# A change to a kernel

A Trainium2 kernel in raw Bass. Each change is traced through the code before it is run; then its result is given, and at the end why.

## The inputs

From the reference program:

~~~python
kernel_name = 'mk_seq_postln_d1_jaxref_r4_79ec0b'
_drawn_inputs = setup_inputs
def setup_inputs(seed: int=0):
    np.random.seed(seed)
    _w = jnp.asarray
    def _L0_attn_setup():
        import jax, jax.numpy as jnp
        import numpy as np
        H = 16
        DK = 128
        DV = 128
        M = 64
        EPS = 1e-05
        CLAMP = 32.0
        ROPE_BASE = 10000.0
        def _rope(x, cos, sin):
            x1, x2 = jnp.split(x, 2, axis=-1)
            return jnp.concatenate([x1 * cos - x2 * sin, x2 * cos + x1 * sin], axis=-1)
        key = jax.random.key(seed)
        ks = jax.random.split(key, 9)
        B, T, D = (1, 512, 512)
        sc = 0.02
        return {'hidden_states': jax.random.normal(ks[0], (B, T, D), jnp.float32), 'Wq': jax.random.normal(ks[1], (H * DK, D), jnp.float32) * sc, 'Wk': jax.random.normal(ks[2], (H * DK, D), jnp.float32) * sc, 'Wv': jax.random.normal(ks[3], (H * DV, D), jnp.float32) * sc, 'Wg': jax.random.normal(ks[4], (H * DV, D), jnp.float32) * sc, 'Wo': jax.random.normal(ks[5], (D, H * DV), jnp.float32) * sc, 'Ws1': jax.random.normal(ks[6], (16, D), jnp.float32) * sc, 'Ws2': jax.random.normal(ks[7], (H * M, 16), jnp.float32) * sc, 'bs2': jnp.zeros((H * M,), jnp.float32), 'g_norm_weight': jnp.ones((DV,), jnp.float32)}
    _L0_attn_in = _L0_attn_setup()
    def _L0_ffn_setup():
        import jax, jax.numpy as jnp
        import numpy as np
        key = jax.random.key(seed)
        k1, k2, k3, k4 = jax.random.split(key, 4)
        B, S, D_IN, D_OUT = (4, 1024, 512, 512)
        x = jax.random.normal(k1, (B, S, D_IN), dtype=jnp.float32)
        weight = jax.random.normal(k2, (D_OUT, D_IN), dtype=jnp.float32) * 0.02
        scale_weight = jax.random.uniform(k3, (D_OUT,), dtype=jnp.float32, minval=0.5, maxval=1.5)
        bias = jax.random.normal(k4, (D_OUT,), dtype=jnp.float32) * 0.02
        return {'x': x, 'weight': weight, 'scale_weight': scale_weight, 'bias': bias}
    _L0_ffn_in = _L0_ffn_setup()
    _d = {'L0_attn_hidden_states': _L0_attn_in['hidden_states'], 'L0_attn_Wq': _L0_attn_in['Wq'], 'L0_attn_Wk': _L0_attn_in['Wk'], 'L0_attn_Wv': _L0_attn_in['Wv'], 'L0_attn_Wg': _L0_attn_in['Wg'], 'L0_attn_Wo': _L0_attn_in['Wo'], 'L0_attn_Ws1': _L0_attn_in['Ws1'], 'L0_attn_Ws2': _L0_attn_in['Ws2'], 'L0_attn_bs2': _L0_attn_in['bs2'], 'L0_attn_g_norm_weight': _L0_attn_in['g_norm_weight'], 'L0_ffn_weight': _L0_ffn_in['weight'], 'L0_ffn_scale_weight': _L0_ffn_in['scale_weight'], 'L0_ffn_bias': _L0_ffn_in['bias']}
    _x0 = _d['L0_attn_hidden_states']
    _d['L0_attn_hidden_states'] = jax.random.normal(jax.random.fold_in(jax.random.key(seed), 1), (4, 512, 512), dtype=_x0.dtype)
    del _x0
    return _d
def setup_inputs(seed=0):
    import zlib
    import numpy as np
    out = dict(_drawn_inputs(seed))
    spreads = {'L0_attn_bs2': (0.0, 0.8), 'L0_attn_g_norm_weight': (1.0, 0.2)}
    factors = {'L0_attn_Wq': 8.0,
     'L0_attn_Wk': 8.0,
     'L0_attn_Ws1': 8.0,
     'L0_attn_Ws2': 8.0,
     'L0_ffn_bias': 3.39}
    for name, (base, spread) in spreads.items():
        noise = np.random.default_rng([zlib.crc32(name.encode()), seed]).standard_normal(out[name].shape)
        drawn = base * np.exp(spread * noise) if base else spread * noise
        out[name] = jnp.asarray(drawn.astype(out[name].dtype))
    for name, factor in factors.items():
        out[name] = (out[name] * factor).astype(out[name].dtype)
    return out
~~~

## The kernel

This version passes the check below. Parts that the changes do not touch are left out, as marked.

~~~python
from contextlib import ExitStack
import concourse.bass as bass
from concourse import mybir
P = 128
BATCH, T, D = 4, 512, 512
HEADS, DK, DV, M = 16, 128, 128, 64
RANK = 16
HG = 4
GROUPS = HEADS // HG
CB = T // P
CHUNKS = BATCH * CB
STEPS = GROUPS * CHUNKS
KT = D // P
F = HG * DK
H = HG * M
CLAMP, EPS = 32.0, 1e-5
SCALE = DK ** -0.5
WQ, WK, WV, WG, WO = range(5)
# ... lines 19 to 23 left out
SMALL = {}
# ... lines 25 to 30 left out
def gated_slot_attention_block(nc, hs_cols, hs_rows, w_groups, ws1, small_in, ffn_w, ffn_scale, ffn_bias, out):
    with ExitStack() as ctx:
        def sb(name, cols, dt=F32):
            return ctx.enter_context(nc.sbuf_tensor(name, [P, cols], dt))
        def bank(name):
            return ctx.enter_context(nc.psum_tensor(name, [P, 512], F32))
# ... lines 37 to 42 stand in the diff
        w_raw = [sb(f"w_raw{s}", KT * F) for s in range(2)]
        ws2_part = sb("ws2_part", HEADS * M, F32R)
        wf_hi, wf_lo = w_hi[WQ], w_lo[WQ]
        small = sb("small_ops", SMALL_COLS)
        cos_t, sin_t, cos_q, sin_q, keep, ident, gn, one_row, u_of_own, u_of_hi, w_of_own, w_of_hi, ws2_raw = [small[:, a:b] for a, b in SMALL.values()]
# ... lines 48 to 54 left out
        masked, o_sq, kT = [sb(n, F)[:, :] for n in ("masked", "o_sq", "kT")]
        gate = [sb(f"gate{s}", F)[:, :] for s in range(2)]
        kv = [sb(f"kv{s}", 2 * F)[:, :] for s in range(2)]
        prob, okT, s_clip = [sb(n, H)[:, :] for n in ("prob", "okT", "s_clip")]
# ... lines 59 to 64 left out
        esT = sb("esT", H)
        enzT = sb("enzT", H)
        cumsT = [sb(f"cumsT{s}", H) for s in range(2)]
        ok_max, p_sum, sum_sq = sb("ok_max", HG), sb("p_sum", HG), sb("sum_sq", HG)
# ... lines 69 to 74 stand in the diff
        part = [sb(f"part{s}", D) for s in range(2)]
        bank_qv, bank_kg, bank_t, bank_a, bank_c, bank_e = [
            bank(n) for n in ("bank_qv", "bank_kg", "bank_t", "bank_a", "bank_c", "bank_e")]
        s1_acc = bank_e[:, H:2 * H]
        esT_acc = bank_e[:, 0:H]
        bank_wo = ctx.enter_context(nc.psum_tensor("bank_wo", [P, 1024], F32))
        bank_s, bank_o = bank_wo[:, 0:512], bank_wo[:, 512:1024]
# ... lines 82 to 84 left out
        def w2_of(h):
            start = 512 * (h % 2) + P * (h // 2)
            return bank_wo[:, start:start + P]
        def o_of(h):
            start = 512 * (h % 2) + H + P * (h // 2)
            return bank_wo[:, start:start + P]
        def okT_of(h):
            rows, at = slice(64 * (h % 2), 64 * (h % 2) + 64), H + P * (h // 2)
            return bank_wo[rows, at:at + P]
        def paired(bank_half):
            return bank_wo[:, :].rearrange("p (e k r x) -> p e k r x", e=2, k=2, x=P)[:, :, bank_half, :, :]
        def by_parity(ap):
            return ap.rearrange("p (r e x) -> p e r x", e=2, x=P)
# ... lines 98 to 112 left out
        part_in = [sem(f"part_in{s}") for s in range(2)]
# ... lines 114 to 116 left out
        stored = [sem(f"stored{s}") for s in range(2)]
        hs_in = [sem(f"hs_in{s}") for s in range(2)]
        w_in = [sem(f"w_in{s}") for s in range(2)]
        halves_set, ones_set, ws2_made = sem("halves_set"), sem("ones_set"), sem("ws2_made")
        u_mm, u_hi_made, u_made = sem("u_mm"), sem("u_hi_made"), sem("u_made")
        ws1_hi_made, ws1_lo_made = sem("ws1_hi_made"), sem("ws1_lo_made")
        hs_hi_made, hs_lo_made = sem("hs_hi_made"), sem("hs_lo_made")
        w_hi_made, w_lo_made, wk_lo_made, wo_hi_made, wo_lo_made = [
            sem(n) for n in ("w_hi_made", "w_lo_made", "wk_lo_made", "wo_hi_made", "wo_lo_made")]
        q_mm, k_mm, v_mm, g_mm, s_mm, out_mm = [sem(n) for n in ("q_mm", "k_mm", "v_mm", "g_mm", "s_mm", "out_mm")]
        a_mm, okT_mm, w2_mm, o_mm, states_mm, esT_mm = [
            sem(n) for n in ("a_mm", "okT_mm", "w2_mm", "o_mm", "states_mm", "esT_mm")]
        kT_mm, pT_mm, ok_mm, oT_mm, s1_mm = [sem(n) for n in ("kT_mm", "pT_mm", "ok_mm", "oT_mm", "s1_mm")]
        s1_made, k_states_made = sem("s1_made"), sem("k_states_made")
        q_turned, q_summed, k_turned, k_summed = [sem(n) for n in ("q_turned", "q_summed", "k_turned", "k_summed")]
        kT_made, v_made, states_made, a_masked, w2_masked = [
# ... lines 133 to 138 stand in the diff
            sem(n) for n in ("o_squared", "sq_summed", "eps_scaled", "var_made", "rms_made", "o_gated_made",
                             "o_norm_made")]
        oT_hi_made, oT_lo_made, part_made = sem("oT_hi_made"), sem("oT_lo_made"), sem("part_made")
        bias_in, wf_scaled_made, wf_hi_made, wf_lo_made = [
            sem(n) for n in ("bias_in", "wf_scaled_made", "wf_hi_made", "wf_lo_made")]
        x_in = [sem(f"x_in{s}") for s in range(LAST)]
        z_out = [sem(f"z_out{s}") for s in range(LAST)]
        norm_sems = [[sem(f"{name}_{what}_made") for what in
                      ("stats", "mean_var", "var_eps", "neg_mean", "rstd", "shift", "rows")]
                     for name in ("first", "second")]
# ... lines 149 to 156 stand in the diff
            return u * (CB - 1) + (c + 1)
        def all_steps_in_line(body):
            for u in range(GROUPS * BATCH):
                g, b = divmod(u, BATCH)
                last = b == BATCH - 1
                changes = last and g < GROUPS - 1
# ... lines 163 to 172 stand in the diff
                     [o_sq, o_gated[:, :], states[:, :], gate[1]]]
        def first_cols(k):
            return slice(F * k, F * k + F)
# ... lines 176 to 187 left out
        def has_low_rank(i):
            return i % 2 == 1 and i + 3 <= CHUNKS
        def hs_loaded(j):
# ... lines 191 to 196 stand in the diff
            return ap.unsqueeze(1).broadcast_to([P, n, ap.shape[1]])
        def over_columns(ap, n):
            return ap.unsqueeze(2).broadcast_to([P, ap.shape[1], n])
        def last_phase(eng, lag_max, tick, begin=LAST, before=LAST, after={}):
# ... lines 201 to 217 left out
        def _(sp):
            def load_hs(slot, chunk):
                sp.dma_start(hs_raw[slot][:, :], hs_cols[chunk]).then_inc(hs_in[slot], 16)
            def load_x(slot, row):
                sp.dma_start(part[slot][:, :], row).then_inc(part_in[slot], 16)
            def load_w(m, g):
                sp.dma_start(w_raw[SLOT[m]][:, :], w_groups[g, m]).then_inc(w_in[SLOT[m]], 16)
            def w_split(hi, lo):
                sp.wait_ge(w_hi_made, hi)
                sp.wait_ge(w_lo_made, lo)
# ... lines 228 to 236 left out
            sp.dma_start(ws1_raw[:, :], ws1).then_inc(ws1_in, 16)
            for k in range(KT):
                load_first(WV, k)
            sp.dma_start(small[:, TABLE_COLS:], small_in[:, TABLE_COLS:]).then_inc(ws2_in, 16)
# ... lines 241 to 243 left out
            sp.wait_ge(q_mm, 2)
            sp.wait_ge(u_mm, 2)
            sp.wait_ge(hs_lo_made, 2)
            load_hs(1, 3)
            sp.wait_ge(k_mm, 1)
            sp.wait_ge(first_lo_made, KT * WK + KT)
            load_w(WO, 0)
            sp.wait_ge(g_mm, 1)
            def load_row(j, s):
# ... lines 253 to 258 stand in the diff
                    sp.dma_start(scale_row[:, :], ffn_scale.partition_broadcast(P)).then_inc(scale_in, 16)
                if left == 1:
                    sp.wait_ge(wf_hi_made, 1)
                    sp.wait_ge(wf_lo_made, 1)
                    for j in range(LAST):
                        load_row(j, j)
                if not left:
                    sp.wait_ge(k_summed, STEPS)
                    sp.dma_start(bias_row[:, :], ffn_bias.partition_broadcast(P)).then_inc(bias_in, 16)
                i = done(u, c)
                if i + 4 <= STEPS:
                    sp.wait_ge(hs_hi_made, i + 2)
                    sp.wait_ge(hs_lo_made, i + 2)
                    load_hs(c % 2, (i + 3) % CHUNKS)
                if c == 0 and last:
                    load_w(WQ, g + 1)
# ... lines 275 to 298 stand in the diff
            all_steps_in_line(step)
            for j in range(LAST, 2 * LAST):
                row_free(j)
                load_row(j, j % LAST)
            sp.wait_ge(part_made, STEPS)
            sp.dma_start(x_dram[STEPS + CHUNKS], part[0][:, :]).then_inc(stored[0], 16)
            for s in range(2):
                sp.wait_ge(stored[s], 16 * LOOP_STORES[s])
# ... lines 307 to 310 left out
            for s in range(LAST):
                sp.wait_ge(z_out[s], 16 * CHUNKS // LAST)
# ... lines 313 to 334 left out
            def tick(t, s):
                j, slot, there = staged(t, s, 2)
                if there:
                    pool.wait_ge(norm_sems[FIRST][ROWS], j + 1)
                    pool.tensor_tensor(x1_bias[slot], x1[slot], bias_row[:, :], ALU.add).then_inc(biased_made, 1)
                for which, lag in ((FIRST, 0), (SECOND, 4)):
                    j, slot, there = staged(t, s, lag)
                    if there:
                        var_eps, rstd = norms[which][VAR_EPS][slot], norms[which][RSTD][slot]
                        pool.wait_ge(norm_sems[which][VAR_EPS], j + 1)
                        pool.tensor_tensor(rstd[:, :], var_eps[:, :], minus_half[:, 0:1], ALU.pow
                                           ).then_inc(norm_sems[which][RSTD], 1)
# ... lines 347 to 380 left out
        def _(act):
            def copy(dst, src, scale=1.0):
                return act.activation(dst, src, ACT.Copy, scale=scale)
# ... lines 384 to 398 left out
            def w_split(m, loads):
                act.wait_ge(w_in[SLOT[m]], 16 * loads)
                copy(w_hi[m][:, :], w_raw[SLOT[m]][:, :]).then_inc(w_hi_made, 1)
# ... lines 402 to 407 left out
            def from_bank(dst, src, wait, n, made):
                act.wait_ge(wait, n)
                copy(dst, src).then_inc(made, 1)
# ... lines 411 to 446 left out
            def tick(t, s, turn=True):
# ... lines 448 to 460 left out
            def step(u, g, b, c, last, left):
# ... lines 462 to 464 left out
                if c % 2 and i + 4 <= STEPS:
                    hs_split(i + 3)
                if not left:
# ... lines 468 to 477 stand in the diff
                if last and c == 3:
                    w_split(WG, next_raw_in(WG, g))
                if left == CB - 2:
                    act.wait_ge(wf_scaled_made, KT)
                    act.wait_ge(q_mm, STEPS)
                    copy(wf_hi[:, :], w_raw[1][:, :]).then_inc(wf_hi_made, 1)
                act.wait_ge(ok_shifted, i)
                act.activation(prob, prob, ACT.Exp).then_inc(prob_made, 1)
                if not left:
# ... lines 487 to 521 stand in the diff
        def _(dve):
            def minus_hi(dst, src, hi):
                return dve.tensor_tensor(dst, src, hi.bitcast(F32), ALU.subtract)
            def u_lo(n, chunks=1):
                dve.wait_ge(u_hi_made, 2 * n)
                cols = slice(0, P * chunks)
                dve.scalar_tensor_tensor(u_all[:, P * (n - chunks):P * n], u_rounded[:, cols].bitcast(F32), u_of_hi,
                                         u_scaled[:, cols], ALU.mult, ALU.add).then_inc(u_made, chunks)
            def ws2_lo(a, b, n):
                dve.wait_ge(ws2_made, n)
                dve.scalar_tensor_tensor(ws2_part[:, a:b], ws2_low[:, a:b].bitcast(F32), w_of_hi,
                                         ws2_raw[:, a:b], ALU.mult, ALU.add).then_inc(ws2_made, 1)
            def first_lo(m, begin=0, end=KT):
                for k in range(begin, end):
                    dve.wait_ge(first_hi_made, KT * m + k + 1)
                    minus_hi(w_lo[m][:, first_cols(k)], first_raw[m][k], w_hi[m][:, first_cols(k)]
                             ).then_inc(first_lo_made, 1)
# ... lines 539 to 568 left out
            def w_split(m, n):
                dve.wait_ge(w_hi_made, n)
                minus_hi(w_lo[m][:, :], w_raw[SLOT[m]][:, :], w_hi[m][:, :]).then_inc(w_lo_made, 1)
# ... lines 572 to 577 left out
            def lo(dst, src, hi, hi_made, n, made):
                dve.wait_ge(hi_made, n)
                minus_hi(dst, src, hi).then_inc(made, 1)
# ... lines 581 to 583 left out
            def make_gate(slot, n):
                dve.wait_ge(th_made, n)
                dve.scalar_tensor_tensor(gate[slot][:, :], gate[slot][:, :], 1.0, bank_kg[:, :], ALU.add, ALU.mult
                                         ).then_inc(gate_made, 1)
            def make_enz(slot, n, first):
                dve.wait_ge(esT_made, n)
                if first and n == 1:
                    dve.wait_ge(ones_set, 1)
                for r in range(2):
                    initial = 0.0 if first else cumsT[1 - slot][:, P * r + P - 1:P * r + P]
                    cols = slice(P * r, P * r + P)
                    dve.tensor_tensor_scan(cumsT[slot][:, cols], ones[:, :], esT[:, cols], initial, ALU.mult, ALU.add
                                           ).then_inc(cumsT_made, 1)
                dve.wait_ge(cumsT_made, 2 * n)
                dve.reciprocal(enzT[:, :], cumsT[slot][:, :])
            def mask_a(n):
# ... lines 600 to 605 stand in the diff
                                  keep.unsqueeze(1).unsqueeze(1).broadcast_to([P, 2, 2, P]), ALU.mult
                                  ).then_inc(w2_masked, 1)
            first_lo(WQ)
# ... lines 609 to 626 left out
            def scale_ffn():
                dve.wait_ge(w_in[1], 16 * FFN_RAW_IN)
                dve.wait_ge(scale_in, 16)
                for k in range(KT):
                    cols = slice(D * k, D * k + D)
                    dve.tensor_tensor(w_raw[1][:, cols], w_raw[1][:, cols], scale_row[:, :], ALU.mult
                                      ).then_inc(wf_scaled_made, 1)
            def split_ffn():
                dve.wait_ge(wf_hi_made, 1)
                minus_hi(wf_lo[:, :], w_raw[1][:, :], wf_hi[:, :]).then_inc(wf_lo_made, 1)
# ... lines 637 to 647 left out
            def x1T_split(j, slot):
                lo(x1T_lo[slot], banks_T[slot][:, :], x1T_hi[slot], x1T_hi_made, j + 1, x1T_lo_made)
            def tick(t, s, split=True):
# ... lines 651 to 655 left out
                if second[2]:
# ... lines 657 to 659 left out
                    dve.tensor_tensor(y_row[slot], banks_ffn[slot][:, :], x1_bias[slot], ALU.add).then_inc(y_made, 1)
# ... lines 661 to 671 left out
                        mean_var(which, slot)
                for which, (j, slot, there) in ((FIRST, first), (SECOND, second)):
                    if there:
# ... lines 675 to 680 stand in the diff
                    dve.wait_ge(k_summed, i)
                    rotate_q(i + 2, bank_qv)
                if not left:
# ... lines 684 to 691 stand in the diff
                    first_lo(WG, 0, 2)
                if last and c == 3:
                    w_split_half(WV, g * 4 + 3, 1)
# ... lines 695 to 699 left out
                if not left:
                    tick(2, 2, split=False)
                if left:
                    rotate_k((c + 1) % CB, n)
# ... lines 704 to 743 stand in the diff
                dve.wait_ge(sq_summed, i)
                dve.wait_ge(eps_scaled, i)
                dve.scalar_tensor_tensor(var[:, :], sum_sq[:, :], 4.0 / DV, eps_sum[:, :], ALU.mult, ALU.add
                                         ).then_inc(var_made, 1)
                if left:
# ... lines 749 to 764 stand in the diff
            tick(5, 1)
            last_part()
            last_phase(dve, 4, tick, begin=6, before=2 * LAST)
        @block.tensor
        def _(pe):
            def product(dst, lhs, rhs, start=True, stop=True, **kw):
                for n, (x, y) in enumerate(((lhs[0], rhs[0]), (lhs[0], rhs[1]), (lhs[1], rhs[0]))):
                    mm = pe.matmul(dst, x, y, start=start and n == 0, stop=stop and n == 2, **kw)
                return mm
            def cols(pair, a, n):
                return tuple(t[:, a:a + n] for t in pair)
# ... lines 776 to 778 left out
            def project_q(n, dst, k):
                pair, half = half_of(n)
                hi, lo = cols((hs_hi[pair % 2], hs_lo[pair % 2]), 2 * P * k, 2 * P)
                for x in range(2):
                    w_cols = slice(F * k + P * (2 * half + x), F * k + P * (2 * half + x) + P)
                    out_cols = dst[:, 2 * P * x:2 * P * x + 2 * P]
                    pe.matmul(out_cols, w_hi[WQ][:, w_cols], hi, start=k == 0 and x == 0, stop=False,
                              skip_group_check=True)
                    pe.matmul(out_cols, w_hi[WQ][:, w_cols], lo, start=False, stop=False, skip_group_check=True)
                    mm = pe.matmul(out_cols, w_lo[WQ][:, w_cols], hi, start=False, stop=k == KT - 1,
                                   skip_group_check=True)
                return mm
            def project(m, dst, j):
                for k in range(KT):
                    mm = product(dst[:, :], chunk_tile(j, k),
                                 cols((w_hi[m], w_lo[m]), F * k, F), start=k == 0, stop=k == KT - 1)
                return mm
            def transposes(src, n=HG, apart=P):
                for h in range(n):
                    mm = pe.transpose(bank_t[:, P * h:P * h + P], src[:, apart * h:apart * h + P], ident)
                return mm
            def w_ready(hi, lo):
                pe.wait_ge(w_hi_made, hi)
                pe.wait_ge(w_lo_made, lo)
            def turn_es(slot, n):
                pe.wait_ge(es_made, n)
                for r in range(2):
                    mm = pe.transpose(esT_acc[:, P * r:P * r + P], es[slot][:, P * r:P * r + P], ident)
                mm.then_inc(esT_mm, 1)
            def s2_of(h):
                at = 2 * P * (h // 2) + P
                return states[64 * (h % 2):64 * (h % 2) + 64, at:at + P]
# ... lines 811 to 813 left out
            def scores(n):
                pe.wait_ge(kT_made, n)
                pe.wait_ge(q_summed, 2 * ((n - 1) // 2) + 2)
                for h in range(HG):
                    mm = pe.matmul(bank_a[:, P * h:P * h + P], kT[:, P * h:P * h + P], qT_of(n, h),
                                   start=True, stop=True)
                mm.then_inc(a_mm, 1)
# ... lines 821 to 841 left out
            for k in range(KT):
                pe.wait_ge(first_in[WQ][k], 16)
                for e, hs in enumerate((hs_first, hs_raw[1])):
                    if k == 0 and e == 1:
                        pe.wait_ge(hs_in[1], hs_loaded(2))
                    for n, dst in ((1, bank_qv), (2, bank_a)):
                        for x in range(2):
                            head = slice(P * (2 * (n - 1) + x), P * (2 * (n - 1) + x) + P)
                            at = P * (2 * x + e)
# ... lines 851 to 854 left out
            first_project(WK, bank_kg).then_inc(k_mm, 1)
# ... lines 856 to 862 left out
            pe.wait_ge(ws2_made, 3)
            pe.wait_ge(u_made, 1)
            pe.matmul(slots_acc, u_all[:, 0:P], ws2_part[:, 0:H], start=True, stop=True).then_inc(s_mm, 1)
            pe.wait_ge(k_turned, 1)
            first_project(WG, bank_kg).then_inc(g_mm, 1)
            turn_es(0, 1)
            pe.wait_ge(k_summed, 1)
            transposes(kv[0], apart=2 * P).then_inc(kT_mm, 1)
            pe.wait_ge(q_turned, 2)
            scores(1)
            def ffn(j, slot):
                pe.wait_ge(x1T_lo_made, j + 1)
                for k in range(KT):
                    mm = product(banks_ffn[slot][:, :], cols((x1T_hi[slot], x1T_lo[slot]), P * k, P),
                                 cols((wf_hi, wf_lo), D * k, D), start=k == 0, stop=k == KT - 1)
                mm.then_inc(ffn_mm, 1)
            def turn_x1(j, slot):
                pe.wait_ge(norm_sems[FIRST][ROWS], j + 1)
                for k in range(KT):
                    mm = pe.transpose(banks_T[slot][:, P * k:P * k + P], x1[slot][:, P * k:P * k + P], ident)
                mm.then_inc(x1T_mm, 1)
            def tick(t, s):
                j, slot, there = staged(t, s, 2)
                if there:
                    ffn(j, slot)
                j, slot, there = staged(t, s, 0)
                if there:
                    turn_x1(j, slot)
            def step(u, g, b, c, last, left):
                i, n = done(u, c), done(u, c, 1)
                now, nxt = c % 2, (c + 1) % 2
# ... lines 894 to 918 left out
                for h in range(HG):
                    head = slice(P * h, P * h + P)
                    mm = pe.matmul(okT_of(h), es[now][:, M * h:M * h + M], masked[:, head], start=h < 2,
                                   stop=c == 0, skip_group_check=True)
                if c:
                    for h in range(HG):
# ... lines 925 to 933 stand in the diff
                if left:
                    pe.wait_ge(gate_made, i)
                    if last and c == CB - 1:
                        pe.wait_ge(wk_lo_made, g + 1)
                    if i == 1:
                        pe.wait_ge(first_lo_made, KT * WK + KT)
                    project(WK, bank_kg, n).then_inc(k_mm, 1)
# ... lines 941 to 949 left out
                if left:
                    if last and c == CB - 1:
                        pe.wait_ge(ws2_made, 6)
# ... lines 953 to 958 left out
                        pe.wait_ge(v_made, i)
                    if last and c == CB - 1:
                        w_ready(g * 4 + 3, g * 3 + 2)
# ... lines 962 to 1028 stand in the diff
            all_steps_in_line(step)
            ffn(1, 1)
            pe.wait_ge(o_gated_made, STEPS)
            turn_x1(3, 3)
            ffn(2, 2)
            pe.wait_ge(o_norm_made, STEPS)
            for h in range(HG):
                mm = pe.transpose(bank_o[:, P * h:P * h + P], o_gated[:, P * h:P * h + P], ident)
            mm.then_inc(oT_mm, 1)
            def last_out():
                pe.wait_ge(oT_lo_made, STEPS)
# ... lines 1040 to 1042 left out
                mm.then_inc(out_mm, 1)
# ... lines 1044 to 1065 left out
    row = np.arange(P)
# ... lines 1067 to 1075 left out
    at = np.arange(P)
# ... lines 1077 to 1109 left out
~~~

## The check

Each version is built for the chip and then run in the instruction-level simulator with its race detector on. The run must end, and the outputs must be finite and agree with the reference within bounds. A version can fail by a data race, a semaphore race, a deadlock, NaN or inf, wrong values, a read of memory that it has not written, or a refusal by the build. The simulator fills memory that was never written with NaN and refuses most reads of bytes that still belong to an earlier tile.

## Change 1, to the kernel above

~~~diff
--- before.py
+++ after.py
@@ -37,6 +37,7 @@
         def sem(name):
             return ctx.enter_context(nc.semaphore(name))
         x_dram = nc.dram_tensor("x_scratch", (1 + CHUNKS + STEPS, P, D), F32, kind="Internal").ap()
+        o_dram = nc.dram_tensor("o_scratch", (P, F), F32, kind="Internal").ap()
         w_hi = [sb(f"w_hi{m}", KT * F, F32R) for m in range(4)]
         w_lo = [sb(f"w_lo{m}", KT * F, F32R) for m in range(4)]
         wo_hi, wo_lo = sb("wo_hi", HG * D, F32R), sb("wo_lo", HG * D, F32R)
@@ -69,6 +70,7 @@
         eps_sum, var, rms = sb("eps_sum", HG), sb("var", HG), sb("rms", HG)
         pT, states, s1 = sb("pT", H), sb("states", 2 * H), sb("s1", H)
         o_gated = sb("o_gated", F)
+        o_blocks, oT_raw = sb("o_blocks", F), sb("oT_raw", F)
         oT = sb("oT", 2 * F, F32R)
         oT_hi, oT_lo = oT[:, 0:F], oT[:, F:2 * F]
         ws2_low = oT
@@ -133,6 +135,7 @@
             sem(n) for n in ("kT_made", "v_made", "states_made", "a_masked", "w2_masked")]
         th_made, gate_made, s_clipped, es_made, esT_made, cumsT_made = [
             sem(n) for n in ("th_made", "gate_made", "s_clipped", "es_made", "esT_made", "cumsT_made")]
+        o_blocks_made, o_blocks_out, oT_in = [sem(n) for n in ("o_blocks_made", "o_blocks_out", "oT_in")]
         ok_scaled, ok_maxed, ok_shifted, prob_made, prob_summed, pT_made = [
             sem(n) for n in ("ok_scaled", "ok_maxed", "ok_shifted", "prob_made", "prob_summed", "pT_made")]
         o_squared, sq_summed, eps_scaled, var_made, rms_made, o_gated_made, o_norm_made = [
@@ -149,8 +152,16 @@
         biased_made, x1T_mm, x1T_hi_made, x1T_lo_made, ffn_mm, y_made = [
             sem(n) for n in ("biased_made", "x1T_mm", "x1T_hi_made", "x1T_lo_made", "ffn_mm", "y_made")]
         LOOP_STORES = [STEPS // 2, STEPS // 2]
-        def parts_of(slot, n):
-            return n - 1 if slot == 0 else n
+        def parts_of(j):
+            return (j + 1) // 2
+        def out_is_late(c):
+            return c < CB - 1
+        def blocks(ap):
+            return ap.rearrange("p (h b x) -> p h b x", h=HG, x=32)
+        def blocks_first(ap):
+            return ap.rearrange("p (b h x) -> p h b x", h=HG, x=32)
+        def pT_acc(c):
+            return bank_e[:, H:2 * H] if out_is_late(c) else bank_t[:, 0:H]
         def done(u, c, ahead=0):
             return u * CB + (c + 1 + ahead)
         def carried(u, c):
@@ -163,10 +174,10 @@
                 for c in range(CB):
                     body(u, g, b, c, changes, CB if changes or not last else CB - 1 - c)
         SLOT = {WQ: 1, WK: 0, WV: 1, WG: 0, WO: 0}
-        def wo_in(g, b):
-            return g * 6 + b + 1
+        def wo_in(g):
+            return g * 3 + 1
         def next_raw_in(m, g):
-            return g * 6 + (5 if m == WK else 6) if SLOT[m] == 0 else g * 2 + (1 if m == WQ else 2)
+            return g * 3 + (2 if m == WK else 3) if SLOT[m] == 0 else g * 2 + (1 if m == WQ else 2)
         hs_first = part[0]
         first_raw = [[w_raw[1][:, F * k:F * k + F] for k in range(KT)], [w_raw[0][:, F * k:F * k + F] for k in range(KT)],
                      [kv[1][:, 0:F], kv[1][:, F:2 * F], qT[1][:, 0:F], qT[1][:, F:2 * F]],
@@ -191,6 +202,10 @@
             return 16 * ((j - 1) // 2 + (1 if j % 2 == 0 else 0))
         def half_of(n):
             return (n - 1) // 2, (n - 1) % 2
+        def per_block(ap):
+            return ap.rearrange("p (h a x) -> p h a x", h=HG, x=32)
+        def turned_blocks(t):
+            return t[:, :].rearrange("p (a h x) -> p h a x", h=HG, x=32)
         def per_head(ap, n=HG):
             return ap.rearrange("p (h x) -> p h x", h=n)
         def over_heads(ap, n=HG):
@@ -253,6 +268,17 @@
                 sp.dma_start(x_row[s], x_dram[j + (1 + STEPS)]).then_inc(x_in[s], 16)
             def row_free(j):
                 sp.wait_ge(norm_sems[FIRST][ROWS], j + (1 - LAST))
+            def store_part(j):
+                sp.wait_ge(part_made, j)
+                sp.dma_start(x_dram[j + CHUNKS], part[j % 2][:, :]).then_inc(stored[j % 2], 16)
+            def turn_o(j):
+                sp.wait_ge(o_blocks_made, j)
+                to = o_dram.rearrange("(b r) (a x) -> a r b x", r=32, x=P)
+                for a in range(4):
+                    sp.dma_start(to[a], o_blocks[32 * a:32 * a + 32, :].rearrange("r (b x) -> r b x", x=P)
+                                 ).then_inc(o_blocks_out, 16)
+                sp.wait_ge(o_blocks_out, 64 * j)
+                sp.dma_start(oT_raw[:, :], o_dram).then_inc(oT_in, 16)
             def step(u, g, b, c, last, left):
                 if left == CB - 1:
                     sp.dma_start(w_raw[1][:, :], ffn_w).then_inc(w_in[1], 16)
@@ -275,24 +301,22 @@
                 if c == 3 and last:
                     sp.wait_ge(wk_lo_made, g + 1)
                     load_w(WG, g + 1)
-                if c == 1 and left >= CB:
-                    sp.wait_ge(wo_hi_made, u + 1)
-                    sp.wait_ge(wo_lo_made, u + 1)
-                    if last:
-                        load_w(WK, g + 1)
-                    else:
-                        load_w(WO, g)
+                if c and i > 2:
+                    store_part(i - 2)
+                if i > 1:
+                    turn_o(i - 1)
+                if c == 1 and last:
+                    sp.wait_ge(wo_hi_made, g + 1)
+                    sp.wait_ge(wo_lo_made, g + 1)
+                    load_w(WK, g + 1)
                 if c == 2 and last:
                     w_split(g * 4 + 1, g * 3 + 1)
                     load_w(WV, g + 1)
-                stores = parts_of((c + 1) % 2, u * (CB // 2) + (c + 1) // 2)
-                if stores > 0:
-                    sp.wait_ge(stored[(c + 1) % 2], stores * 16)
-                row = u * CB + c
-                load_x((c + 1) % 2, hs_rows[row] if row < CHUNKS else x_dram[row + 1])
-                if row:
-                    sp.wait_ge(part_made, row)
-                    sp.dma_start(x_dram[row + CHUNKS], part[c % 2][:, :]).then_inc(stored[c % 2], 16)
+                if i > 2:
+                    sp.wait_ge(stored[i % 2], parts_of(i - 2) * 16)
+                load_x(i % 2, hs_rows[i - 1] if i <= CHUNKS else x_dram[i])
+                if not out_is_late(c):
+                    store_part(i - 1)
                 if c == 3 and last:
                     w_split(g * 4 + 4, g * 3 + 3)
                     load_w(WO, g + 1)
@@ -468,10 +492,11 @@
                     tick(1, 1)
                 if has_low_rank(i):
                     u_hi(i + 3, 2)
-                if i > 1:
-                    if i == 2:
-                        act.wait_ge(ws2_made, 6)
-                    from_bank(oT_hi, bank_t[:, :], oT_mm, i - 1, oT_hi_made)
+                if c == 1 and b == 0:
+                    if g:
+                        act.wait_ge(out_mm, i - 2)
+                    act.wait_ge(w_in[0], wo_in(g) * 16)
+                    copy(wo_hi[:, :], w_raw[0][:, :], gn).then_inc(wo_hi_made, 1)
                 if last and c == 1:
                     act.wait_ge(q_mm, i + 2)
                     w_split(WQ, next_raw_in(WQ, g))
@@ -487,35 +512,48 @@
                     tick(2, 2)
                 if left:
                     exp_s((c + 1) % 2, n)
+                if i > 1:
+                    if i == 2:
+                        act.wait_ge(ws2_made, 6)
+                    if i > 2:
+                        act.wait_ge(out_mm, i - 2)
+                    from_bank(per_block(oT_hi), turned_blocks(oT_raw), oT_in, 16 * (i - 1), oT_hi_made)
+                if left:
                     from_bank(kv_of((c + 1) % 2, 1), per_head(bank_qv[:, :]), v_mm, n, v_made)
                 if last and c == 2:
                     w_split(WK, next_raw_in(WK, g))
-                if c == 0:
-                    if i > 1:
-                        act.wait_ge(out_mm, i - 1)
-                    act.wait_ge(w_in[0], wo_in(g, b) * 16)
-                    copy(wo_hi[:, :], w_raw[0][:, :], gn).then_inc(wo_hi_made, 1)
                 if left == 1:
                     tick(0, 0)
                 if c % 2 and i + 4 <= STEPS:
                     hs_split(i + 4)
-                if left:
+                def turned_es():
+                    act.wait_ge(w2_mm, i)
                     from_bank(esT[:, :], esT_acc, esT_mm, n, esT_made)
+                def gate_and_k():
                     act.wait_ge(g_mm, n)
                     act.activation(gate[(c + 1) % 2][:, :], bank_kg[:, :], ACT.Tanh, scale=0.5).then_inc(th_made, 1)
                     from_bank(kT[:, :], bank_t[:, :], kT_mm, n, kT_made)
-                if not left:
-                    tick(3, 3)
-                act.wait_ge(o_mm, i)
-                act.activation(by_parity(o_sq[:, :]), paired(1), ACT.Square).then_inc(o_squared, 1)
-                if c < CB - 1:
+                def square_o():
+                    act.wait_ge(o_mm, i)
+                    act.activation(by_parity(o_sq[:, :]), paired(1), ACT.Square).then_inc(o_squared, 1)
+                if out_is_late(c):
+                    gate_and_k()
+                    turned_es()
                     act.wait_ge(states_mm, carried(u, c))
                     copy(state_of(states, 0), state_of(bank_c, 0)).then_inc(k_states_made, 1)
                     copy(state_of(states, 1), state_of(bank_c, 1)).then_inc(states_made, 1)
+                    square_o()
                     from_bank(s1[:, :], s1_acc, s1_mm, carried(u, c), s1_made)
+                else:
+                    if left:
+                        turned_es()
+                        gate_and_k()
+                    else:
+                        tick(3, 3)
+                    square_o()
             all_steps_in_line(step)
             turned_x1(3, 3)
-            from_bank(oT_hi, bank_o[:, :], oT_mm, STEPS, oT_hi_made)
+            from_bank(oT_hi, bank_o[:, :], oT_mm, 1, oT_hi_made)
             tick(4, 0, turn=False)
             last_phase(act, 4, tick, begin=5, before=2 * LAST)
         @block.vector
@@ -600,6 +638,16 @@
                 dve.wait_ge(a_mm, n)
                 dve.tensor_tensor(per_head(masked[:, :]), per_head(bank_a[:, :]), over_heads(keep), ALU.mult
                                   ).then_inc(a_masked, 1)
+            def add_part(j, bank_out):
+                dve.wait_ge(out_mm, j)
+                dve.wait_ge(part_in[j % 2], parts_of(j) * 16)
+                dve.tensor_tensor(part[j % 2][:, :], bank_out[:, :], part[j % 2][:, :], ALU.add
+                                  ).then_inc(part_made, 1)
+            def turn_blocks(j):
+                dve.wait_ge(o_norm_made, j)
+                if j > 1:
+                    dve.wait_ge(o_blocks_out, 64 * (j - 1))
+                dve.transpose(blocks_first(o_blocks[:, :]), blocks(o_gated[:, :])).then_inc(o_blocks_made, 1)
             def mask_w2(n):
                 dve.wait_ge(w2_mm, n)
                 dve.tensor_tensor(by_parity(masked[:, :]), paired(0),
@@ -675,6 +723,10 @@
                         norm_factors(which, j, slot)
             def step(u, g, b, c, last, left):
                 i, n = done(u, c), done(u, c, 1)
+                if c and i > 2:
+                    add_part(i - 2, bank_t)
+                if i > 1:
+                    turn_blocks(i - 1)
                 if last and c == 3:
                     w_split_half(WV, g * 4 + 3, 0)
                 if i + 2 <= STEPS:
@@ -684,8 +736,6 @@
                     x1T_split(0, 0)
                 dve.wait_ge(okT_mm, i)
                 dve.scalar_tensor_tensor(okT, okT_acc, SCALE, enzT[:, :], ALU.mult, ALU.mult).then_inc(ok_scaled, 1)
-                if i > 1:
-                    lo(oT_lo, bank_t[:, :], oT_hi, oT_hi_made, i - 1, oT_lo_made)
                 if has_low_rank(i):
                     u_lo(i + 3, 2)
                 if i == 1:
@@ -704,40 +754,51 @@
                     clip(n)
                 dve.wait_ge(prob_made, i)
                 dve.tensor_reduce(p_sum[:, :], per_head(prob), AX.X, ALU.add).then_inc(prob_summed, 1)
-                dve.wait_ge(pT_mm, i)
-                dve.tensor_tensor(pT[:, :], bank_t[:, 0:H], enzT[:, :], ALU.mult).then_inc(pT_made, 1)
                 dve.wait_ge(prob_summed, i)
                 dve.scalar_tensor_tensor(eps_sum[:, :], p_sum[:, :], 4 * EPS, p_sum[:, :], ALU.mult, ALU.mult
                                          ).then_inc(eps_scaled, 1)
-                if i == 1:
-                    first_lo(WG, 2, 4)
-                if last and c == 1:
-                    w_split(WQ, g * 4 + 1)
-                if last and c == 3:
-                    w_split(WG, g * 4 + 4)
-                if left == CB - 1:
-                    scale_ffn()
-                if left == CB - 2:
-                    split_ffn()
-                if left == 1:
-                    tick(0, 0)
-                    tick(1, 1)
-                if not left:
-                    tick(3, 3)
-                if i > 1:
-                    dve.wait_ge(out_mm, i - 1)
-                    dve.wait_ge(part_in[c % 2], parts_of(c % 2, u * (CB // 2) + c // 2 + 1) * 16)
-                    dve.tensor_tensor(part[c % 2][:, :], bank_a[:, :], part[c % 2][:, :], ALU.add
-                                      ).then_inc(part_made, 1)
-                mask_w2(i)
-                if not left:
-                    x1T_split(2, 2)
-                if left:
-                    make_enz((c + 1) % 2, n, c == CB - 1)
+                def scale_pT():
+                    dve.wait_ge(pT_mm, i)
+                    dve.tensor_tensor(pT[:, :], pT_acc(c), enzT[:, :], ALU.mult).then_inc(pT_made, 1)
+                def low_oT():
+                    if i > 1:
+                        lo(per_block(oT_lo), turned_blocks(oT_raw), per_block(oT_hi), oT_hi_made, i - 1, oT_lo_made)
+                if out_is_late(c):
+                    if i == 1:
+                        first_lo(WG, 2, 4)
+                    if c == 1 and b == 0:
+                        dve.wait_ge(wo_hi_made, g + 1)
+                        dve.scalar_tensor_tensor(wo_lo[:, :], w_raw[0][:, :], gn, wo_hi[:, :].bitcast(F32),
+                                                 ALU.mult, ALU.subtract).then_inc(wo_lo_made, 1)
+                    if last and c == 1:
+                        w_split(WQ, g * 4 + 1)
+                    if left == CB - 1:
+                        scale_ffn()
+                    if left == CB - 2:
+                        split_ffn()
+                    low_oT()
+                    if left == 1:
+                        tick(0, 0)
+                        tick(1, 1)
+                    scale_pT()
                     make_gate((c + 1) % 2, n)
+                    mask_w2(i)
+                    make_enz((c + 1) % 2, n, False)
+                else:
+                    low_oT()
+                    scale_pT()
+                    if last and c == 3:
+                        w_split(WG, g * 4 + 4)
+                    if not left:
+                        tick(3, 3)
+                    add_part(i - 1, bank_a)
+                    mask_w2(i)
+                    if not left:
+                        x1T_split(2, 2)
+                    if left:
+                        make_enz((c + 1) % 2, n, True)
+                        make_gate((c + 1) % 2, n)
                 dve.wait_ge(o_squared, i)
-                if i > 1:
-                    dve.wait_ge(oT_mm, i - 1)
                 dve.tensor_tensor(by_parity(o_gated[:, :]), paired(1), by_parity(gate[c % 2]), ALU.mult
                                   ).then_inc(o_gated_made, 1)
                 dve.tensor_reduce(sum_sq[:, :], per_head(o_sq[:, :]), AX.X, ALU.add).then_inc(sq_summed, 1)
@@ -749,16 +810,12 @@
                     mask_a(n)
                 if i == 1:
                     ws2_lo(H, GROUPS * H, 5)
-                if c == 0:
-                    dve.wait_ge(wo_hi_made, u + 1)
-                    dve.scalar_tensor_tensor(wo_lo[:, :], w_raw[0][:, :], gn, wo_hi[:, :].bitcast(F32),
-                                             ALU.mult, ALU.subtract).then_inc(wo_lo_made, 1)
             all_steps_in_line(step)
             def last_oT():
                 lo(oT_lo, bank_o[:, :], oT_hi, oT_hi_made, STEPS, oT_lo_made)
             def last_part():
                 dve.wait_ge(out_mm, STEPS)
-                dve.wait_ge(part_in[0], STEPS // 2 * 16)
+                dve.wait_ge(part_in[0], parts_of(STEPS) * 16)
                 dve.tensor_tensor(part[0][:, :], bank_a[:, :], part[0][:, :], ALU.add).then_inc(part_made, 1)
             tick(4, 0, split=False)
             last_oT()
@@ -925,9 +982,6 @@
                         mm = pe.matmul(okT_of(h), s1[:, M * h:M * h + M], qT_of(i, h), start=False, stop=True,
                                        skip_group_check=True)
                 mm.then_inc(okT_mm, 1)
-                if i > 1:
-                    pe.wait_ge(o_norm_made, i - 1)
-                    transposes(o_gated).then_inc(oT_mm, 1)
                 if not left:
                     pe.wait_ge(esT_made, i)
                     turn_x1(1, 1)
@@ -962,67 +1016,89 @@
                     if i == 1:
                         pe.wait_ge(first_lo_made, KT * WV + KT)
                     project(WV, bank_qv, n).then_inc(v_mm, 1)
-                pe.wait_ge(prob_made, i)
-                if i > 1:
-                    pe.wait_ge(oT_lo_made, i - 1)
-                transposes(prob, HG // 2).then_inc(pT_mm, 1)
-                if c == 1:
-                    pe.wait_ge(wo_hi_made, u + 1)
-                    pe.wait_ge(wo_lo_made, u + 1)
-                if i > 1:
-                    for h in range(HG):
-                        mm = product(bank_a[:, :], cols((oT_hi, oT_lo), P * h, P), cols((wo_hi, wo_lo), D * h, D),
-                                     start=h == 0, stop=h == HG - 1)
-                    mm.then_inc(out_mm, 1)
-                pe.wait_ge(pT_made, i)
-                pe.wait_ge(esT_made, i)
-                if left:
-                    pe.wait_ge(s_clipped, n)
-                for h in range(HG):
-                    rows, at = slice(64 * (h % 2), 64 * (h % 2) + 64), slice(P * (h // 2), P * (h // 2) + P)
-                    mm = pe.matmul(w2_of(h), esT[rows, at], pT[rows, at], start=True, stop=True)
-                if c:
+                def turn_prob():
+                    pe.wait_ge(prob_made, i)
+                    if c and i > 2:
+                        pe.wait_ge(part_made, i - 2)
+                    for r in range(2):
+                        mm = pe.transpose(pT_acc(c)[:, P * r:P * r + P], prob[:, P * r:P * r + P], ident)
+                    mm.then_inc(pT_mm, 1)
+                def project_out(bank_out):
+                    if c == 1 and b == 0:
+                        pe.wait_ge(wo_hi_made, g + 1)
+                        pe.wait_ge(wo_lo_made, g + 1)
+                    if i > 1:
+                        pe.wait_ge(oT_lo_made, i - 1)
+                        for h in range(HG):
+                            mm = product(bank_out[:, :], cols((oT_hi, oT_lo), P * h, P), cols((wo_hi, wo_lo), D * h, D),
+                                         start=h == 0, stop=h == HG - 1)
+                        mm.then_inc(out_mm, 1)
+                def w2_products():
+                    pe.wait_ge(pT_made, i)
+                    pe.wait_ge(esT_made, i)
+                    if left:
+                        pe.wait_ge(s_clipped, n)
                     for h in range(HG):
                         rows, at = slice(64 * (h % 2), 64 * (h % 2) + 64), slice(P * (h // 2), P * (h // 2) + P)
-                        mm = pe.matmul(o_of(h), pT[rows, at], s2_of(h), start=False, stop=False,
-                                       skip_group_check=True)
-                mm.then_inc(w2_mm, 1)
-                if left:
-                    pe.wait_ge(esT_made, i)
-                    turn_es(nxt, n)
+                        mm = pe.matmul(w2_of(h), esT[rows, at], pT[rows, at], start=True, stop=True)
+                    if c:
+                        for h in range(HG):
+                            rows, at = slice(64 * (h % 2), 64 * (h % 2) + 64), slice(P * (h // 2), P * (h // 2) + P)
+                            mm = pe.matmul(o_of(h), pT[rows, at], s2_of(h), start=False, stop=False,
+                                           skip_group_check=True)
+                    mm.then_inc(w2_mm, 1)
+                def project_gate():
                     pe.wait_ge(k_turned, n)
                     if last and c == CB - 1:
                         w_ready(g * 4 + 4, g * 3 + 3)
                     if i == 1:
                         pe.wait_ge(first_lo_made, KT * WG + KT)
                     project(WG, bank_kg, n).then_inc(g_mm, 1)
+                def turn_k():
                     pe.wait_ge(k_summed, n)
                     transposes(kv[nxt], apart=2 * P).then_inc(kT_mm, 1)
-                if not left:
-                    pe.wait_ge(part_made, i - 1)
-                    turn_x1(2, 2)
-                pe.wait_ge(w2_masked, i)
-                for h in range(HG):
-                    head = slice(P * h, P * h + P)
-                    mm = pe.matmul(o_of(h), masked[:, head], kv[now][:, 2 * P * h + P:2 * P * h + 2 * P], start=False, stop=True,
-                                   skip_group_check=True)
-                mm.then_inc(o_mm, 1)
-                if c < CB - 1:
+                def o_products():
+                    pe.wait_ge(w2_masked, i)
+                    for h in range(HG):
+                        head = slice(P * h, P * h + P)
+                        mm = pe.matmul(o_of(h), masked[:, head], kv[now][:, 2 * P * h + P:2 * P * h + 2 * P], start=False, stop=True,
+                                       skip_group_check=True)
+                    mm.then_inc(o_mm, 1)
+                if out_is_late(c):
+                    project_gate()
+                    turn_prob()
+                    turn_k()
+                    pe.wait_ge(esT_made, i)
+                    turn_es(nxt, n)
+                    w2_products()
                     for h in range(HG):
                         mm = pe.matmul(bank_c[64 * (h % 2):64 * (h % 2) + 64, 2 * P * (h // 2):2 * P * (h // 2) + 2 * P],
                                        es[now][:, M * h:M * h + M], kv[now][:, 2 * P * h:2 * P * h + 2 * P],
                                        start=c == 0 and h < 2, stop=True, skip_group_check=True)
                     mm.then_inc(states_mm, 1)
-                if left:
-                    if i > 1:
-                        pe.wait_ge(part_made, i - 1)
-                    scores(n)
-                if c < CB - 1:
+                    o_products()
                     pe.wait_ge(k_states_made, carried(u, c))
-                    pe.wait_ge(esT_made, n)
                     for r in range(2):
                         mm = pe.transpose(s1_acc[:, P * r:P * r + P], states[:, 2 * P * r:2 * P * r + P], ident)
                     mm.then_inc(s1_mm, 1)
+                    scores(n)
+                    project_out(bank_t)
+                else:
+                    turn_prob()
+                    project_out(bank_a)
+                    w2_products()
+                    if left:
+                        pe.wait_ge(esT_made, i)
+                        turn_es(nxt, n)
+                        project_gate()
+                        turn_k()
+                    else:
+                        pe.wait_ge(part_made, i - 1)
+                        turn_x1(2, 2)
+                    o_products()
+                    if left:
+                        pe.wait_ge(part_made, i - 1)
+                        scores(n)
             def ws2_cols(g, next_group):
                 g = g + 1 if next_group else g
                 return ws2_part[:, bass.ds(g * H, H)]
~~~

### Trace

1. The diff, in order.
   - New DRAM `o_dram`, and SBUF `o_blocks` and `oT_raw` (2 KiB per partition each). New semaphores `o_blocks_made`, `o_blocks_out`, `oT_in`.
   - `parts_of(j)`, `pT_acc(c)` (`bank_e` upper half for c<3, else `bank_t`), and `wo_in`/`next_raw_in` with 3 slot-0 loads per group.
   - SP: `store_part`, `turn_o`, reordered stores and loads of `part`.
   - ACT: `wo_hi` once per group, `oT_hi` from `oT_raw`, reordered tail.
   - DVE: `turn_blocks`, `add_part`, two orders of the tail.
   - PE: the `o_gated` transposes leave the loop, `project_out(bank_t)` ends steps c<3, and `turn_es` now comes before `w2_products`.

2. Does the new transpose give the old layout? The DVE turns 32×32 blocks, so `o_blocks[32a+r, 128b+32h+x] = o[32a+x, 128h+32b+r]`. The rearrangement `"(b r) (a x) -> a r b x"` puts this at `o_dram[32b+r, 128a+32h+x]`. Reading `oT_raw` as `(a h x)` into `(h a x)` gives `oT_hi[p, 128h+32a+x] = o[32a+x, 128h+p]`. That is the per-head transpose. The DMA partition slice is dim 0 on the SBUF side, so the addressing is legal.

3. Can the chain of DMAs race?
   - `turn_o(j)` issues four DMAs, each +16, then waits `o_blocks_out` for 64*j, the full sum of everything issued. The DRAM read therefore follows all four writes.
   - Overwriting `o_blocks` waits for 64*(j-1).
   - Overwriting `o_dram` and `oT_raw` needs the previous read and both consumers finished. ACT waits `oT_in` 16*(j-1), and DVE `low_oT` waits `oT_hi_made`. DVE then reaches `turn_blocks(j)` later in its own strict queue, and SP waits `o_blocks_made` j. Closed.

4. `part` counts.
   - i=1 loads slot 1, i=2 slot 0, i=3 slot 1 after `stored[1]` ≥ parts_of(1)*16 = 16.
   - Stores: c=1 stores i-2, c=2 stores i-2, c=3 stores i-2 and i-1, c=0 none. At i=5 (c=0), part 3 was already stored at i=4.
   - The last step, 64, stores 62 and 63, and the tail stores 64. parts_of(64)=32 equals `LOOP_STORES`.
   - For i=17, `x_dram[17]` is what `store_part(1)` wrote (1+16), and its completion was waited long before. Closed.

5. Output weights.
   - Slot 0 loads: WO 1, WK 2, WG 3, WO 4, which matches `wo_in(1)=4`, `next_raw_in(WK,0)=2` and `next_raw_in(WG,0)=3`.
   - At g=1, c=0 (i=17) `project_out` handles part 16 with the old weights. At i=18 ACT waits `out_mm` 16 before overwriting `wo_hi`. DVE follows through `wo_hi_made` 2, and PE waits both counts before part 17. Correct.

6. `oT_hi` and `oT_lo`. ACT waits `out_mm` i-2 before writing `oT_hi`, so product i-2 has read both. At i=2, `ws2_made` 6 protects the aliased `ws2_low`. The loop gives `oT_hi_made` 63 and the tail gives 64. The one remaining `oT_mm` increment matches the wait for 1. Closed.

7. `bank_t`.
   - It holds kT until `scores(n)` waits `kT_made`, then takes the late output product.
   - In the next step `turn_prob` waits `part_made` i-2 before `turn_k` in PE order. At c=3 pT itself is in `bank_t`, and `w2_products` waits `pT_made` before `turn_k`.
   - `bank_a` at c=3 is guarded by `part_made` i-1 before `scores`. The okT matmuls read `masked` just before; the wait for `a_masked` is in left-out lines. No fault is visible.

8. Is there a cycle in a late step? ACT order is oT_hi, v, gate and kT, then `w2_mm` i. PE order is gate, prob, k, es, w2. PE needs `pT_made`, which DVE gives after `low_oT`, which needs `oT_hi_made`. ACT issues that before its `g_mm` and `w2_mm` waits, and SP reaches `turn_o(i-1)` after the hidden-state waits already met by earlier splits. At c=3, SP waits `part_made` i-1 only after WG is loaded. No cycle appears.

9. SBUF reuse under the moved order. `esT` is read by `w2_products`, and ACT `turned_es` waits `w2_mm` i before overwriting. `kT` is overwritten after `g_mm` n, behind `scores(i)` on PE. `gate[nxt]` was read by DVE one step earlier, before `ok_shifted` i. `states` is overwritten after the o matmuls in `w2_products` that read it. All close.

10. `bank_e` in a late step (c=0, i=1). PE runs, in this order:
    - `turn_prob()`: writes `bank_e[:, H:2H]`, increments `pT_mm`
    - `turn_k()`: waits `k_summed` n
    - `pe.wait_ge(esT_made, i)`
    - `turn_es(nxt, n)`: waits `es_made` n, writes `bank_e[:, 0:H]`
    - `w2_products()`: only here `pe.wait_ge(pT_made, i)`

    DVE runs `dve.wait_ge(pT_mm, i)` and then reads `pT_acc(c)`, which is `bank_e[:, H:2H]`. Does anything order `turn_es`'s write with that read?

11. Each candidate edge is tested.
    - `k_summed` n derives from the K rotation, which DVE issues before `scale_pT`.
    - `esT_made` i belongs to the previous turn.
    - `es_made` n comes from `exp_s`, which precedes the ACT waits for v, gate and k and waits on nothing after `scale_pT`.
    - In the other direction, `scale_pT` waits only `pT_mm` i, raised before `turn_es`. `low_oT` before it waits `oT_hi_made` i-1, not `esT_mm`.

    The two accesses are unordered. Both cover all 128 partitions of one 2 KiB bank, at different columns. The Trainium skill's PSUM page says a TensorE write and a VectorE read of the same bank × quadrant at one time collide even at disjoint columns, so the guard must be by bank.

12. Did the old code have this overlap? Its pT was in `bank_t`, and `turn_es` followed the `pT_made` wait. Its s1 transposes carried `pe.wait_ge(esT_made, n)`, whose visible use is keeping PE off `bank_e` while ACT reads the other half. The new s1 transposes keep that order through `k_states_made`, issued after `turned_es`. ACT's own read of `esT_acc` is kept off DVE's read by `w2_mm`. Only `turn_es` against `scale_pT` has no guard, in every step with c<3.

13. Timing may hide it. When `low_oT` waits for the DMA round trip, `turn_es` may finish before DVE reads. At i=1 `low_oT` is empty, so DVE can read directly after `pT_mm` while PE goes through four transposes and then `turn_es`. Waits do not exclude overlap.

14. Weighing. Layout, counts, stores, weights and SBUF reuse hold. The one fault found is the unordered pair on `bank_e`, first met at step i=1. The forecast is a data race of the PSUM bank kind. The doubt is whether the detector judges by bank and by ordering or only by actual overlap or shared bytes; in the latter case the version would pass.

Verdict before the run: it fails with a data race (chance of passing: 45 in 100).

### Result

The version failed with a data race.

~~~text
PsumBankConflict: PSUM bank conflict (core 0): DVE READ(bank_e) and the earlier PE WRITE(bank_e) both use PSUM bank 5, partitions 0-31, and nothing orders them: the earlier instruction is PE instruction #146 and engine DVE is only synchronized with PE instructions through #140.
Prior Instruction I-7360 :  PE Matmult out=[dt.float32@bank_e_set+128:[[512, 128], [1, 128]]] in=[dt.float32@small_ops_set+1920:[[3078, 128], [1, 128]], dt.float32@es1_set+128:[[256, 128], [1, 128]]] start_tensor_calc=True stop_tensor_calc=True is_transpose=True tile_size=(128, 128) tile_position=(0, 0)  update:S[esT_mm]++1
Current Instruction I-3773 : DVE TensorTensor wait:S[pT_mm]>=1 out=[dt.float32@pT_set:[[256, 128], [1, 256]]] in=[dt.float32@bank_e_set+256:[[512, 128], [1, 256]], dt.float32@enzT_set:[[256, 128], [1, 256]]] op=AluOpType.mult  update:S[pT_made]++1
~~~

## Trying a fix

Steps 10 and 11 found it: PE #146 is the `esT_mm` transpose of `turn_es`, and the DVE read of `bank_e` columns from 256 is `scale_pT`. DVE is synchronized only through #140. `turn_es` needs the `pT_made` wait ahead of it; the early branch already has that order.

~~~diff
--- before.py
+++ after.py
@@ -1069,4 +1069,5 @@
                     turn_prob()
                     turn_k()
+                    pe.wait_ge(pT_made, i)
                     pe.wait_ge(esT_made, i)
                     turn_es(nxt, n)
~~~

`pT_made` i is raised when DVE has finished reading `bank_e`, so `turn_es` can no longer overlap that read. `scale_pT` needs `pT_mm` i, already issued, and `oT_hi_made` i-1, which ACT gives before its `w2_mm` wait; neither needs the new `esT_mm`, so no cycle appears. No count or space changes. The remaining risk is a later fault hidden by this first stop, perhaps in the final ticks whose lines are left out. Chance of passing: 80 in 100.

The patched version passed the check.

The pass confirms that the missing order was the only fault this check found. The patch cures it: PE cannot write `bank_e` in `turn_es` until DVE has read pT. It keeps the whole change but gives up the overlap of the es transposes with `scale_pT`, and so with the `low_oT` ahead of it. The `pT_made` wait inside `w2_products` is now redundant in late steps. The patched version was not run on a chip.

## Why change 1 failed

The rule is in the message and on the Trainium skill's PSUM page: two engines on one bank and quadrant need an order, even at disjoint columns. By the same page, when the two accesses overlap in time on a chip, the run ends with a collision error and the read mostly returns wrong data.

The trace in hindsight. The forecast of the kind of failure was right. Steps 10 and 11 decided it, by finding that `scale_pT` waits only for `pT_mm` i, while `turn_es` comes before the `pT_made` wait. Step 12 rightly says that the old order protected `bank_e`. The result settles step 14's doubt: the checker judges by bank and by ordering, since the columns at +128 and +256 are disjoint. Step 13's chance that timing hides the pair did not help the version. Step 11 leans on the left-out body of `exp_s` and the left-out rotation lines, and step 7 on a left-out wait for `a_masked`. Step 12's order through `k_states_made` held in the run of the patched version, which has no separate wait for `esT_made` n before the s1 transposes.

To carry over. When a change moves a PSUM temporary into a half of a shared bank or reorders its producer, list every TensorE write to that bank between the temporary's completion increment and PE's wait for its reader. Disjoint columns do not order them. The same holds for any two different engines among TensorE, ScalarE and VectorE, reads included, on one bank and one 32-partition quadrant. Accesses in different quadrants or different banks do not collide.
